# A change to a kernel

A Trainium2 kernel in raw Bass. Each change is traced through the code before it is run; then its result is given, and at the end why.

## The inputs

From the reference program:

~~~python
kernel_name = 'mk_lm_tower_d2_tok_ids256_r4_97fa5b'
~~~

The reference program's inputs, by name, type and shape:

~~~text
x: int32 [32, 512]
itok_BS_0_255: int32 [32, 512]
itok_BS_0_511: int32 [32, 512]
itok_BS_0_127: int32 [32, 512]
itok_BS_0_63: int32 [32, 512]
itok_BS_0_3: int32 [32, 512]
L0_tok_E_et: float32 [64, 16]
L0_tok_E_fc: float32 [64, 16]
L0_tok_E_sc: float32 [128, 16]
L0_tok_E_of: float32 [128, 16]
L0_tok_E_tt: float32 [64, 16]
L0_tok_E_rc: float32 [4, 16]
L0_tok_W: float32 [64, 96]
L0_tok_b: float32 [64]
L0_tok_gamma: float32 [64]
L0_tok_beta: float32 [64]
L0_attn_pre_g: float32 [64]
L0_attn_pre_b: float32 [64]
L0_attn_post_g: float32 [64]
L0_attn_post_b: float32 [64]
L0_attn_norm_w: float32 [2, 64]
L0_attn_inproj_w: float32 [2, 512, 64]
L0_attn_conv_w: float32 [2, 256, 1, 4]
L0_attn_conv_b: float32 [2, 256]
L0_attn_xproj_w: float32 [2, 48, 256]
L0_attn_dtproj_w: float32 [2, 256, 16]
L0_attn_dtproj_b: float32 [2, 256]
L0_attn_A_log: float32 [2, 256, 16]
L0_attn_D_param: float32 [2, 256]
L0_attn_outproj_w: float32 [2, 64, 256]
L0_attn_normf_w: float32 [64]
L0_ffn_Wg: float32 [8, 64]
L0_ffn_bg: float32 [8]
L0_ffn_W1: float32 [8, 256, 64]
L0_ffn_b1: float32 [8, 256]
L0_ffn_W2: float32 [8, 64, 256]
L0_ffn_b2: float32 [8, 64]
L1_attn_Wq: float32 [64, 64]
L1_attn_bq: float32 [64]
L1_attn_Wk: float32 [64, 64]
L1_attn_bk: float32 [64]
L1_attn_Wv: float32 [64, 64]
L1_attn_bv: float32 [64]
L1_attn_Wo: float32 [64, 64]
L1_attn_bo: float32 [64]
L1_ffn_gate_w: float32 [64, 16]
L1_ffn_gate_b: float32 [16]
L1_ffn_w1: float32 [16, 64, 128]
L1_ffn_b1: float32 [16, 128]
L1_ffn_w2: float32 [16, 128, 64]
L1_ffn_b2: float32 [16, 64]
L1_ffn_gamma: float32 [64]
L1_ffn_beta: float32 [64]
~~~

## The kernel

This version passes the check below. Parts that the changes do not touch are left out, as marked.

~~~python
from contextlib import ExitStack
import concourse.bass as bass
from concourse import mybir
ALU = mybir.AluOpType
ACT = mybir.ActivationFunctionType
F32 = mybir.dt.float32
BF16 = mybir.dt.bfloat16
I32 = mybir.dt.int32
AX = mybir.AxisListType.X
P = 128
CREDIT = 2
DEEP = 4
EPS = 1e-5
DROPPED = -1e30
def wait_all(eng, passed, *waits):
    for sem, value in waits:
        eng.wait_ge(sem, value)
    eng.sem_inc(passed, 1)
class Steps:
    def __init__(self, eng, sem, base, passed=None):
        self.eng, self.sem, self.base, self.n, self.passed = eng, sem, base, 0, passed
    def then(self, ins):
        ins.then_inc(self.sem, 1)
        self.n += 1
        if self.passed is not None:
            wait_all(self.eng, self.passed, (self.sem, self.base + self.n))
        else:
            self.eng.wait_ge(self.sem, self.base + self.n)
# ... lines 29 to 32 left out
        self.nc, self.t, self.B, self.S, self.D = nc, t, B, S, D
        self.T = S // P
        self.H = ctx.enter_context(nc.sbuf_tensor("H", [P, B, self.T, D], F32))
        self.kept_h = nc.dram_tensor("kept_h", [P, B, self.T, D], F32)
        self.ident = ctx.enter_context(nc.sbuf_tensor("ident", [P, P], F32))
        self.used = []
    def semaphore(self, ctx, name):
        sem = ctx.enter_context(self.nc.semaphore(name))
# ... lines 41 to 50 left out
    D = shape[-1]
    st.then(nc.vector.reduce_sum(total, x, axis=AX))
# ... lines 53 to 55 left out
    return nc.vector.reduce_sum(total, square, axis=AX)
def token_stage(net, X):
    nc, t, B, S, D, T = net.nc, net.t, net.B, net.S, net.D, net.T
# ... lines 59 to 65 left out
    with ExitStack() as ctx:
        def sb(name, shape, dt=F32):
            return ctx.enter_context(nc.sbuf_tensor(name, shape, dt))
        def sem(name):
            return net.semaphore(ctx, name)
# ... lines 71 to 87 left out
        rstd = sb("rstd", [P, NT])
        cen = sb("cen", SHAPE)
        sq = sb("sq", SHAPE)
        h = [sb(f"h{k}", SHAPE) for k in range(2)]
        z = [ctx.enter_context(nc.psum_tensor(f"z{k}", SHAPE, F32)) for k in range(2)]
        tab_ps = ctx.enter_context(nc.psum_tensor("tab_ps", [P, NK, D], F32))
        sum_ps = ctx.enter_context(nc.psum_tensor("sum_ps", [KW, 1], F32))
        loaded = sem("loaded")
        set_up = sem("set_up")
# ... lines 97 to 193 left out
            def normalise(p, k, turn, following=None):
                xr = X[:, bass.ds(p * 2, 2)].rearrange("p b t d -> p (b t) d")
                hr = h[k][:]
                st = Steps(dve, dve_step, p * STEPS, passed=dve_passed)
                dve.wait_ge(z_ready, p + 1)
                for n, (src, dst) in enumerate(((z[k][:], hr), (hr, xr), (xr, xr))):
                    centre_and_variance(nc, st, src, total[:], cen[:], sq[:], SHAPE).then_inc(var_ready, 1)
                    if following is not None and n < 2:
                        one_hot(*following, range(n * NK // 2, (n + 1) * NK // 2))
                    dve.wait_ge(rstd_ready, p * 3 + (n + 1))
                    if n == 0 and not (isinstance(turn, int) and turn == 0):
                        dve.wait_ge(h_kept[k], turn * 16)
                    st.then(nc.vector.tensor_tensor(dst, cen[:], rstd[:].unsqueeze(2).to_broadcast(SHAPE), ALU.mult))
                    if n == 2:
                        dve.sem_inc(x_scaled, 1)
                    if n == 0:
                        g, b = affine[:, n, :], affine[:, n + 1, :]
                        st.then(nc.vector.tensor_tensor(dst, dst, g.unsqueeze(1).to_broadcast(SHAPE), ALU.mult))
                        st.then(nc.vector.tensor_tensor(dst, dst, b.unsqueeze(1).to_broadcast(SHAPE), ALU.add))
                        dve.sem_inc(h_ready, 1)
                assert st.n == STEPS
# ... lines 215 to 226 left out
        def _(pe):
# ... lines 228 to 231 left out
            for tile in range(NK):
                last = nc.tensor.matmul(tab_ps[:, tile, :], emb[:, tile, :], weff[:, tile, :], start=True, stop=True)
            last.then_inc(tables_ready, 1)
            pe.wait_ge(table_split, 4)
            def project(p, k):
# ... lines 237 to 239 left out
                for m in range(NT):
                    for tile in range(NK):
                        for part in range(3):
                            last = nc.tensor.matmul(z[k][:, m, :], hot[k][:, tile, m * P:(m + 1) * P],
# ... lines 244 to 260 left out
RING = 8
# ... lines 262 to 264 left out
ON_POOL = (0, 4, 8, 12)
def states_in_order(NS):
    return [n for n in range(NS) if n not in ON_POOL] + list(ON_POOL)
def mamba_stage(net, X, layer):
    nc, t, B, S, D, T = net.nc, net.t, net.B, net.S, net.D, net.T
    NC, NS = t["m_A_log"].shape[2:4]
    R = t["m_dtproj_w"].shape[1]
# ... lines 272 to 276 left out
    BY_VECTOR = states_in_order(NS)[:NV]
    place = {n: j for j, n in enumerate(states_in_order(NS))}
    L = layer
    with ExitStack() as ctx:
        def sb(name, shape, dt=F32):
            return ctx.enter_context(nc.sbuf_tensor(f"m{L}_{name}", shape, dt))
        def sem(name):
            return net.semaphore(ctx, f"m{L}_{name}")
        def bank(name, *shape):
            return ctx.enter_context(nc.psum_tensor(f"m{L}_{name}", [P, *shape], F32))
# ... lines 287 to 302 left out
        sq = sb("sq", [P, T, D])
        ssq = sb("ssq", [P, T])
        rstd = sb("rstd", [P, T])
        xn = sb("xn", [P, T, 2, D])
        xT = sb("xT", [P, S + 3])
# ... lines 308 to 322 left out
        c_rows = [nc.dram_tensor(f"m{L}_c_rows{k}", [NP, S], F32) for k in range(2)]
# ... lines 324 to 330 left out
        Y = bank("Y", NC, S)
        dA = bank("dA", SLOTS, S)
        loaded, pads, w_step, weights_ready = sem("loaded"), sem("pads"), sem("w_step"), sem("weights_ready")
        decay_ready = sem("decay_ready")
        sq_ready, ssq_ready, var_eps, rstd_ready = sem("sq_ready"), sem("ssq_ready"), sem("var_eps"), sem("rstd_ready")
        xn_ready, xT_ps_ready, xT_ready = sem("xn_ready"), sem("xT_ps_ready"), sem("xT_ready")
# ... lines 337 to 350 left out
        def rows(eng, first, body):
            first()
            body(0, 0, False, True, True)
            with eng.Fori(0, B // 2 - 2) as i:
                for k in range(2):
                    body(i * 2 + (k + 1), 1 - k, True, True, True)
            body(B - 3, 1, True, True, True)
            body(B - 2, 0, True, True, False)
            body(B - 1, 1, True, False, False)
        LOADS = 12
        SCANS = NC * RING
        @block.sync
        def _(sp):
# ... lines 364 to 393 left out
            def first():
# ... lines 395 to 404 left out
        def _(pool):
# ... lines 406 to 446 left out
            def first():
# ... lines 448 to 469 left out
        def _(act):
# ... lines 471 to 482 left out
            def normalise(r):
                wait_all(act, act_passed, (rstd_ready, r + 1), (xT_ps_ready, r))
                for m in range(T):
                    last = nc.scalar.activation(xn[:, m], row(r)[:, m].unsqueeze(1).to_broadcast([P, 2, D]), ACT.Identity,
                                                scale=rstd[:, m:m + 1])
                last.then_inc(xn_ready, 1)
            def copy_xT(r):
                act.wait_ge(xT_ps_ready, r + 1)
                act.wait_ge(proj_ready, r * 4)
                nc.scalar.copy(xT[0:D, 2:S + 2], W1[0:D, :])
                nc.scalar.copy(xT[D:2 * D, 3:S + 3], W1[D:2 * D, :]).then_inc(xT_ready, 1)
            def stage(r, pieces):
                act.wait_ge(silu_done, r)
                for j in pieces:
                    act.wait_ge(proj_ready, r * 4 + (j + 1))
                    bias = conv_b[:, j:j + 1] if j < NC else 0.0
# ... lines 499 to 544 left out
            def first():
# ... lines 546 to 593 left out
        def _(dve):
# ... lines 595 to 660 left out
            def first():
# ... lines 662 to 691 left out
        def _(pe):
# ... lines 693 to 695 left out
            def transpose(r):
                pe.wait_ge(xn_ready, r + 1)
                pe.wait_ge(dt_ps_read, r * NC)
                for m in range(T):
                    last = nc.tensor.transpose(W1[:, m * P:(m + 1) * P], xn[:, m].rearrange("p a d -> p (a d)"), net.ident[:])
                last.then_inc(xT_ps_ready, 1)
            def project_u(r, c):
# ... lines 703 to 705 left out
                for pair in range(2):
                    last = nc.tensor.matmul((W0, W1)[c][:], w_u[:, pair, c * P:(c + 1) * P],
# ... lines 708 to 714 left out
            def project_ssm(r, k):
                pe.wait_ge(silu_done, r + 1)
                pe.wait_ge(staged, r * 4 + 4)
                for c in range(NC):
                    last = nc.tensor.matmul(W1[:], w_x[:, c, :], u[k][:, c, :], start=(c == 0), stop=(c == NC - 1))
# ... lines 720 to 741 left out
            def sum_state(r, n):
# ... lines 743 to 745 left out
                for c in range(NC):
                    last = nc.tensor.matmul(Y[:, c, :], net.ident[:], hC[place[n] % 2][:, c, :], start=(n == BY_VECTOR[0]),
                                            stop=False)
                last.then_inc(summed, 1)
            def sum_pool_state(r, n, c):
                j = ON_POOL.index(n)
                pe.wait_ge(pool_hc_ready, r * NP + (j + 1))
                last = nc.tensor.matmul(Y[:, c, :], net.ident[:], hC_pool[j % 2][:, c, :], start=False, stop=(n == ON_POOL[-1]))
                if c == NC - 1:
                    last.then_inc(pool_summed, 1)
            def output(r, more):
# ... lines 757 to 762 left out
                for m in range(T):
                    for c in range(NC):
                        last = nc.tensor.matmul(W0[:, m * D:(m + 1) * D], yg[:, c, m * P:(m + 1) * P], w_out[:, c, :],
                                                start=(c == 0), stop=(c == NC - 1))
                last.then_inc(out_ready, 1)
            def first():
# ... lines 769 to 811 left out
def mamba_end_stage(net, X):
    nc, t, B, S, D, T = net.nc, net.t, net.B, net.S, net.D, net.T
    G = 4 if B % 4 == 0 else 2
    GROUPS = B // G
    SHAPE = [P, G * T, D]
    with ExitStack() as ctx:
        def sb(name, shape, dt=F32):
            return ctx.enter_context(nc.sbuf_tensor(f"e_{name}", shape, dt))
        def sem(name):
            return net.semaphore(ctx, f"e_{name}")
# ... lines 822 to 824 left out
        total, rstd = sb("total", [P, G * T]), sb("rstd", [P, G * T])
        sq_x, sq = sb("sq_x", SHAPE), sb("sq", SHAPE)
        v, cen, w = sb("v", SHAPE), sb("cen", SHAPE), sb("w", SHAPE)
        kept = [sb(f"kept{k}", SHAPE) for k in range(2)]
        kept_loaded = [sem(f"kept_loaded{k}") for k in range(2)]
        loaded, set_up, dve_step, pool_step = sem("loaded"), sem("set_up"), sem("dve_step"), sem("pool_step")
# ... lines 831 to 835 left out
        def rows(tensor, i):
            return tensor[:, bass.ds(i * G, G)].rearrange("p b t d -> p (b t) d")
# ... lines 838 to 928 left out
def experts_stage(net, name, final_out):
    nc, t, B, S, D, T = net.nc, net.t, net.B, net.S, net.D, net.T
    E = t[f"{name}_gate"].shape[1]
# ... lines 932 to 935 left out
    RING = 4
    XC = 4
    EARLY = LEAD // PER
    PARTS = 3 * E
    F = D - 1
    final = final_out is not None
    with ExitStack() as ctx:
        def sb(n, shape, dt=F32):
            return ctx.enter_context(nc.sbuf_tensor(f"{name}_{n}", shape, dt))
        def sem(n):
            return net.semaphore(ctx, f"{name}_{n}")
        def bank(n, *shape):
            return ctx.enter_context(nc.psum_tensor(f"{name}_{n}", [P, *shape], F32))
# ... lines 949 to 959 left out
        both = sb("both", [P, D])
        half = sb("half", [P, T])
        total, rstd = sb("total", [P, T]), sb("rstd", [P, T])
        cen, sq = sb("cen", [P, T, D]), sb("sq", [P, T, D])
        xn = [sb(f"xn{k}", [P, T, 2, D]) for k in range(2)]
        x_kept = [sb(f"x_kept{k}", [P, T, D]) for k in range(2)]
        xT = [sb(f"xT{k}", [P, S]) for k in range(2)]
# ... lines 967 to 983 left out
        loaded, set_up, made = sem("loaded"), sem("set_up"), sem("made")
        ln_step, gate_step, out_step = sem("ln_step"), sem("gate_step"), sem("out_step")
        root_step, store_step = sem("root_step"), sem("store_step")
        var_ready, rstd_ready, xn_ready, x_kept_ready = sem("var_ready"), sem("rstd_ready"), sem("xn_ready"), sem("x_kept_ready")
        xT_ps_ready, xT_ready, gates_ready, gates_read = sem("xT_ps_ready"), sem("xT_ready"), sem("gates_ready"), sem("gates_read")
# ... lines 989 to 995 left out
        pool_passed, pe_passed, dve_passed = sem("pool_passed"), sem("pe_passed"), sem("dve_passed")
        block = ctx.enter_context(nc.Block())
        LOADS = 12 + 2 * final
        full, small = [P, T, D], [P, T, E]
# ... lines 1000 to 1003 left out
        def rows(eng, first, body):
            first()
            body(0, 0, False, True, True)
            with eng.Fori(0, B // 2 - 2) as i:
                for k in range(2):
                    body(i * 2 + (k + 1), 1 - k, True, True, True)
            body(B - 3, 1, True, True, True)
            body(B - 2, 0, True, True, False)
            body(B - 1, 1, True, False, False)
# ... lines 1013 to 1035 left out
        def _(pool):
# ... lines 1037 to 1048 left out
            def keep_x(r, k):
# ... lines 1050 to 1052 left out
                nc.gpsimd.tensor_copy(x_kept[k][:], xn[k][:, :, 0, :]).then_inc(x_kept_ready, 1)
            def store_row(r, k, turn):
# ... lines 1055 to 1058 left out
                if not (isinstance(turn, int) and turn == 0):
                    wait_all(pool, pool_passed, (stored[k], turn * 16))
# ... lines 1061 to 1065 left out
            def first():
# ... lines 1067 to 1090 left out
        def _(act):
            act.wait_ge(set_up, SET_UP)
            act.sem_inc(hid_ready, 2)
            def relu(r, i):
# ... lines 1095 to 1097 left out
                nc.scalar.activation(hid[i % RING][:], h_ps[i % 2][:], ACT.Relu).then_inc(hid_ready, 1)
            def copy_xT(r, k):
                act.wait_ge(xT_ps_ready, r + 1)
                if not (isinstance(r, int) and r < 2):
                    act.wait_ge(xc_ready, r * EP - EP)
                nc.scalar.copy(xT[k][0:F, :], front_ps[0:F, :])
                nc.scalar.copy(xT[k][D:D + F, :], front_ps[D:D + F, :]).then_inc(xT_ready, 1)
            def weigh(r):
                act.wait_ge(diff_ready, r + 1)
                nc.scalar.activation(prob[:, 0, :], prob[:, 0, :], ACT.Exp).then_inc(exp_ready, 1)
            def copy_combT(r, k):
# ... lines 1109 to 1112 left out
                nc.scalar.copy(combT16[k][0:PARTS, :], front_ps[0:PARTS, :]).then_inc(combT_ready, 1)
                nc.scalar.copy(combT[k][:], front_ps[0:PARTS, :]).then_inc(combT_ready, 1)
            def copy_yT(r):
                act.wait_ge(down_done, r * Q + (Q + RING))
                act.wait_ge(back_ready, r)
                nc.scalar.copy(yT[:], y_ps[:]).then_inc(yT_ready, 1)
            def first():
# ... lines 1120 to 1137 left out
        def _(dve):
            dve.wait_ge(loaded, 16 * LOADS)
            dve.wait_ge(set_up, SET_UP)
# ... lines 1141 to 1155 left out
            def centre(r):
                st = Steps(dve, ln_step, r * LN_STEPS, dve_passed)
                h = row_of_H(r)
                st.then(nc.vector.reduce_sum(total[:], h, axis=AX))
                st.then(nc.vector.scalar_tensor_tensor(cen[:], total[:].unsqueeze(2).to_broadcast(full), -1.0 / D, h,
                                                       ALU.mult, ALU.add))
            def variance(r):
                st = Steps(dve, ln_step, r * LN_STEPS + 2)
                st.then(nc.vector.tensor_tensor(sq[:], cen[:], cen[:], ALU.mult))
                nc.vector.reduce_sum(total[:], sq[:], axis=AX).then_inc(var_ready, 1)
            def normalise(r, k):
                dve.wait_ge(rstd_ready, r + 1)
                if not (isinstance(r, int) and r < 2):
                    dve.wait_ge(xT_ps_ready, r - 1)
                    if final:
                        dve.wait_ge(x_kept_ready, r - 1)
                shape = [P, T, 2, D]
                nc.vector.tensor_tensor(xn[k][:], cen[:].unsqueeze(2).to_broadcast(shape),
                                        rstd[:].unsqueeze(2).unsqueeze(3).to_broadcast(shape), ALU.mult).then_inc(xn_ready, 1)
# ... lines 1175 to 1181 left out
            def find_rest(r):
# ... lines 1183 to 1187 left out
                nc.vector.tensor_tensor(prob[:, 0, :], second, first_best, ALU.subtract).then_inc(diff_ready, 1)
# ... lines 1189 to 1203 left out
            def split(r):
# ... lines 1205 to 1208 left out
                st.then(nc.vector.tensor_tensor(parts[:, :, 2, :], comb[:], parts[:, :, 1, :], ALU.subtract))
                dve.sem_inc(parts_ready, 1)
            def scale_x(r, k, p):
                e = r * EP + p
                dve.wait_ge(c_ready, e + 1)
                if p == 0:
                    dve.wait_ge(xT_ready, r + 1)
                if not (isinstance(r, int) and r == 0 and p < XC):
                    dve.wait_ge(h_ready, (e - (XC - 1)) * PER)
                nc.vector.tensor_tensor(xc[p % XC][:], xT[k][:], c_ps[:], ALU.mult).then_inc(xc_ready, 1)
# ... lines 1219 to 1226 left out
            def centre_out(r):
                st = Steps(dve, out_step, r * OUT_STEPS)
                dve.wait_ge(back_taken, r + 1)
                dve.wait_ge(row_done, r)
                st.then(nc.vector.reduce_sum(total2[:], joined[:], axis=AX))
                st.then(nc.vector.scalar_tensor_tensor(cen2[:], total2[:].unsqueeze(2).to_broadcast(full), -1.0 / D, joined[:],
                                                       ALU.mult, ALU.add))
            def variance_out(r):
                st = Steps(dve, out_step, r * OUT_STEPS + 2)
                st.then(nc.vector.tensor_tensor(sq2[:], cen2[:], cen2[:], ALU.mult))
                nc.vector.reduce_sum(total2[:], sq2[:], axis=AX).then_inc(var2_ready, 1)
            def first():
                for r in range(2):
                    centre(r)
                    variance(r)
                    normalise(r, r)
                    dve.wait_ge(xn_ready, r + 1)
# ... lines 1244 to 1250 left out
            def body(r, k, back, more, norm):
                for i in range(Q):
# ... lines 1253 to 1262 left out
                    if norm and i == EXPERT_VECTOR["centre"]:
                        centre(r + 2)
                    if norm and i == EXPERT_VECTOR["variance"]:
                        variance(r + 2)
                    if norm and i == EXPERT_VECTOR["normalise"]:
                        normalise(r + 2, k)
# ... lines 1269 to 1277 left out
                    elif ahead % PER == 0 and more:
# ... lines 1279 to 1284 left out
            rows(dve, first, body)
        @block.tensor
        def _(pe):
            pe.wait_ge(loaded, 16 * LOADS)
            pe.wait_ge(set_up, SET_UP)
            pe.wait_ge(made, MADE)
            pe.sem_inc(down_done, RING)
            def turn_x(r, k):
                if isinstance(r, int) and r == 0:
                    wait_all(pe, pe_passed, (xn_ready, r + 1))
                else:
                    wait_all(pe, pe_passed, (combT_ready, r * 2), (xn_ready, r + 1))
                for m in range(T):
                    last = nc.tensor.transpose(front_ps[:, m * P:(m + 1) * P], xn[k][:, m].rearrange("p a d -> p (a d)"), net.ident[:])
                last.then_inc(xT_ps_ready, 1)
            def find_gates(r, k):
                if isinstance(r, int) and r == 0:
                    wait_all(pe, pe_passed, (xT_ready, r + 1))
                else:
                    wait_all(pe, pe_passed, (gates_read, r), (xT_ready, r + 1))
                    if not (isinstance(r, int) and r == 1):
                        wait_all(pe, pe_passed, (back_taken, r - 2))
                for m in range(T):
                    last = nc.tensor.matmul(back_ps[:, T * D + m * E:T * D + (m + 1) * E], xT[k][0:D, m * P:(m + 1) * P], w_gate[:],
                                            start=True, stop=True)
                last.then_inc(gates_ready, 1)
            def turn_weights(r):
                wait_all(pe, pe_passed, (xT_ready, r + 1), (parts_ready, r + 1))
                for m in range(T):
                    last = nc.tensor.matmul(front_ps[0:PARTS, m * P:(m + 1) * P], parts[:, m].rearrange("p a e -> p (a e)"),
                                            ident16[:], start=True, stop=True)
                last.then_inc(combT_ps_ready, 1)
# ... lines 1317 to 1322 left out
            def up(r, i):
# ... lines 1324 to 1328 left out
                for h in range(2):
                    last = nc.tensor.matmul(h_ps[i % 2][:, h, :], w1[h * D:(h + 1) * D, i, :], xc[p % XC][h * D:(h + 1) * D, :],
                                            start=True, stop=True)
                last.then_inc(h_ready, 1)
            def down(r, i):
# ... lines 1334 to 1337 left out
                for h in range(2):
                    last = nc.tensor.matmul(y_ps[h * D:(h + 1) * D, :], w2[:, i, h, :], hid[i % RING][:, h, :],
                                            start=(i == 0), stop=(i == Q - 1))
                last.then_inc(down_done, 1)
            def turn_y(r, k, rows_read):
                wait_all(pe, pe_passed, (back_taken, r), (gates_read, rows_read))
                wait_all(pe, pe_passed, (yT_ready, r + 1))
                for m in range(T):
                    y = back_ps[:, m * D:(m + 1) * D]
                    nc.tensor.matmul(y, yT[:, m * P:(m + 1) * P], both[:], start=True, stop=False)
                    last = nc.tensor.matmul(y, combT[k][:, m * P:(m + 1) * P], b2[:], start=False, stop=True)
                last.then_inc(back_ready, 1)
            def first():
                turn_x(0, 0)
# ... lines 1352 to 1355 left out
                turn_x(1, 1)
            def body(r, k, back, more, norm):
                for i in range(Q):
                    up(r, i)
                    if i % 2 == 1:
                        for j in (i - LAG - 1, i - LAG):
                            if j >= 0:
                                down(r, j)
                            elif back:
                                down(r - 1, j + Q)
                    if more and i == EXPERT_TENSOR["gates"]:
                        find_gates(r + 1, 1 - k)
                    if back and i == EXPERT_TENSOR["turn_y"]:
                        turn_y(r - 1, 1 - k, r + 2 if more else B)
                    if more and i == EXPERT_TENSOR["turn_weights"]:
                        turn_weights(r + 1)
                    ahead = i + LEAD
                    if ahead % PER == 0 and ahead < Q:
                        spread(r, k, ahead // PER)
                    elif ahead % PER == 0 and more:
                        spread(r + 1, 1 - k, (ahead - Q) // PER)
                    if norm and i == EXPERT_TENSOR["turn_x"]:
                        turn_x(r + 2, k)
                if not more:
                    for i in range(Q - LAG, Q):
                        down(r, i)
                    turn_y(r, k, B)
            rows(pe, first, body)
# ... lines 1384 to 1390 stand in the diff
        def sem(n):
# ... lines 1392 to 1447 stand in the diff
            nc.gpsimd.memset(xT[:], 1.0).then_inc(set_up, 1)
            for k in range(2):
                nc.gpsimd.memset(v[k][:], 1.0).then_inc(set_up, 1)
            pool.wait_ge(set_up, SET_UP)
            with pool.Fori(0, B) as r:
                wait_all(pool, pool_passed, (var_ready, r + 1))
                st = Steps(pool, pool_step, r)
                st.then(nc.gpsimd.tensor_scalar(rstd[:], total[:], 1.0 / D, EPS, ALU.mult, ALU.add))
                nc.gpsimd.tensor_tensor(rstd[:], rstd[:], half[:], ALU.pow).then_inc(rstd_ready, 1)
        @block.scalar
        def _(act):
# ... lines 1459 to 1505 stand in the diff
                st.then(nc.vector.reduce_sum(total[:], h, axis=AX))
                st.then(nc.vector.scalar_tensor_tensor(cen[:], total[:].unsqueeze(2).to_broadcast(full), -1.0 / D, h, ALU.mult, ALU.add))
            def variance(r):
                st = Steps(dve, ln_step, r * LN_STEPS + (LN_STEPS - 1))
                st.then(nc.vector.tensor_tensor(sq[:], cen[:], cen[:], ALU.mult))
                nc.vector.reduce_sum(total[:], sq[:], axis=AX).then_inc(var_ready, 1)
            def normalise(r):
# ... lines 1513 to 1523 stand in the diff
                nc.vector.tensor_tensor(o[:], ops[:, :, 0:D], factor[:].unsqueeze(2).to_broadcast(full), ALU.mult).then_inc(o_taken, 1)
                st.then(nc.vector.tensor_tensor(row_of_H(r), row_of_H(r), bo[:].unsqueeze(1).to_broadcast(full), ALU.add))
# ... lines 1526 to 1633 stand in the diff
        net = Net(nc, ctx, t, B, S, D)
        token_stage(net, net.H)
        net.clear_semaphores()
        for layer in range(2):
            mamba_stage(net, net.H, layer)
            net.clear_semaphores()
        mamba_end_stage(net, net.H)
        net.clear_semaphores()
        experts_stage(net, "f0", None)
        net.clear_semaphores()
        attention_stage(net)
        net.clear_semaphores()
        experts_stage(net, "f1", out)
        net.clear_semaphores()
def lay_out(i):
    import numpy as np
    def c(*a, axis=0):
        return np.concatenate([np.asarray(x) for x in a], axis)
    a = {k: np.asarray(v) for k, v in i.items()}
    t = {"ident": np.eye(P, dtype=np.float32)}
    for name, k in (("id_event", "x"), ("id_fault", "itok_BS_0_255"), ("id_syscall", "itok_BS_0_511"),
                    ("id_opcode", "itok_BS_0_127"), ("id_transition", "itok_BS_0_63"), ("id_result", "itok_BS_0_3")):
        t[name] = a[k]
    W = a["L0_tok_W"]
    D = W.shape[0]
    tables = [("et", 0, 0, 0), ("fc", 0, 16, 64), ("sc", 1, 0, 0), ("of", 2, 0, 0), ("tt", 3, 0, 0), ("rc", 3, 16, 64)]
    E = np.zeros((33, 4, P), np.float32)
    Wt = np.zeros((32, 4, D), np.float32)
    ids = np.full((P, 4), -1, np.float32)
    for n, (name, tile, row, col) in enumerate(tables):
# ... lines 1664 to 1679 left out
    R, NS = a["L0_attn_dtproj_w"].shape[2], a["L0_attn_A_log"].shape[2]
    bc = xp[:, R:]
    c_rows = bc[:, NS:][:, states_in_order(NS)]
    c_rows = c(c_rows, np.zeros_like(c_rows), axis=1)
    rows = c(c_rows, c_rows, c_rows, xp[:, :R], bc[:, :NS], axis=1).transpose(0, 2, 1)
    t |= {"m_in_w": c(inw, inw, axis=1), "m_norm_w": c(a["L0_attn_norm_w"], a["L0_attn_norm_w"], axis=1)[:, :, None],
          "m_conv_w": a["L0_attn_conv_w"][:, :, 0, :].transpose(0, 2, 1), "m_conv_b": channels(a["L0_attn_conv_b"]),
          "m_xproj_w": channels(rows), "m_dtproj_w": a["L0_attn_dtproj_w"].transpose(0, 2, 1),
          "m_dtproj_b": channels(a["L0_attn_dtproj_b"]), "m_A_log": channels(a["L0_attn_A_log"]),
          "m_D": channels(a["L0_attn_D_param"]), "m_out_w": channels(a["L0_attn_outproj_w"].transpose(0, 2, 1))}
    def experts(name, w1, b1, w2, b2, gate, gate_b):
        E, H, D = w1.shape
# ... lines 1692 to 1705 left out
    wq, wk, bq, bk = a["L1_attn_Wq"], a["L1_attn_Wk"], a["L1_attn_bq"], a["L1_attn_bk"]
    t |= {"a_wq": c(wq.T, bq[None]), "a_wk": c(wk.T, bk[None]), "a_wv": c(a["L1_attn_Wv"], a["L1_attn_bv"][:, None], axis=1),
          "a_wo": a["L1_attn_Wo"].T, "a_bo": a["L1_attn_bo"],
          "a_first": c(c(wq[0:1].T, bq[None, 0:1]), c(wk[0:1].T, bk[None, 0:1]), axis=1)}
    return {k: np.ascontiguousarray(v) for k, v in t.items()}
def kernel(**inputs):
# ... lines 1712 to 1717 left out
    B, S = inputs["x"].shape
    D = inputs["L0_tok_W"].shape[0]
# ... lines 1720 to 1722 left out
~~~

## The check

Each version is built for the chip and then run in the instruction-level simulator with its race detector on. The run must end, and the outputs must be finite and agree with the reference within bounds. A version can fail by a data race, a semaphore race, a deadlock, NaN or inf, wrong values, a read of memory that it has not written, or a refusal by the build. The simulator fills memory that was never written with NaN and refuses most reads of bytes that still belong to an earlier tile. The race detector takes semaphore waits and drains, with what follows from them, as order. Queue order serves between TensorE's matmuls and transposes, except in the row-tile case below; on another engine it does not order a compute instruction's write after an earlier compute instruction's read, whatever the distance. It also counts as data races, when nothing orders them, two engines on one PSUM bank and 32-partition quadrant, reads included; two matmuls from different row tiles of one tiling mode into one bank and quadrant; and two Pool instructions in which different Q7 cores both read or both write the same 16 partitions, the cores being counted from each operand's start partition. A wait on an engine's compute instruction covers its earlier compute instructions. Most reads of SBUF or PSUM bytes last written under another tensor's name are refused, padding included.

## Change 1, to the kernel above

~~~diff
--- before.py
+++ after.py
@@ -1384,7 +1384,8 @@
 def attention_stage(net):
     nc, t, B, S, D, T = net.nc, net.t, net.B, net.S, net.D, net.T
     SCALE = float(D) ** -0.5
-    RING = 4
+    F = D - 1
+    HALVES = T // 2
     with ExitStack() as ctx:
         def sb(n, shape, dt=F32):
             return ctx.enter_context(nc.sbuf_tensor(f"a_{n}", shape, dt))
@@ -1392,56 +1393,76 @@
             return net.semaphore(ctx, f"a_{n}")
         def bank(n):
             return ctx.enter_context(nc.psum_tensor(f"a_{n}", [P, S], F32))
-        wq = sb("wq", [D + 1, D])
-        wk = sb("wk", [D + 1, D])
-        wv = sb("wv", [D, D + 1])
+        wq, wq_last = sb("wq", [D, 2, D]), sb("wq_last", [F, D])
+        wk, wk_last = sb("wk", [P, 2, D]), sb("wk_last", [P, D])
+        wv, wv2 = sb("wv", [D, D + 1]), sb("wv2", [D, 2, D])
         wo = sb("wo", [D, D])
-        wvo = sb("wvo", [D + 1, D + 2])
+        wvo = sb("wvo", [P, D + 2])
+        first_last = sb("first_last", [P, 2])
         bo = sb("bo", [P, D])
         half = sb("half", [P, T])
         total, rstd = sb("total", [P, T]), sb("rstd", [P, T])
-        cen, sq, xn = sb("cen", [P, T, D]), sb("sq", [P, T, D]), sb("xn", [P, T, D])
-        xT = sb("xT", [D + 1, S])
-        qT = [sb(f"qT{k}", [D, S]) for k in range(2)]
-        kT = [sb(f"kT{k}", [D, S]) for k in range(2)]
+        cen, sq, xn = sb("cen", [P, T, D]), sb("sq", [P, T, D]), sb("xn", [P, T, 2, D])
+        xT = sb("xT", [P, S])
+        qT = [sb(f"qT{k}", [P, S]) for k in range(2)]
+        kT = [sb(f"kT{k}", [P, S]) for k in range(2)]
         v = [sb(f"v{k}", [P, T, D + 1]) for k in range(2)]
         mask = [sb(f"mask{k}", [P, T, 2]) for k in range(2)]
         mx, bias = sb("mx", [P, T]), sb("bias", [P, T])
-        p = [sb(f"p{k}", [P, S]) for k in range(RING)]
-        pT = [sb(f"pT{k}", [P, T, P]) for k in range(2)]
+        p = [sb(f"p{m}", [P, S]) for m in range(T)]
+        pT = [sb(f"pT{m}", [P, T, P]) for m in range(T)]
         factor = sb("factor", [P, T])
         o = sb("o", [P, T, D])
         s_ps = [bank(f"s_ps{k}") for k in range(2)]
         pT_ps = [bank(f"pT_ps{k}") for k in range(2)]
         o_ps = [bank(f"o_ps{k}") for k in range(2)]
         xk_ps, qv_ps = bank("xk_ps"), bank("qv_ps")
-        loaded, set_up, wvo_ps_ready, wvo_ready = sem("loaded"), sem("set_up"), sem("wvo_ps_ready"), sem("wvo_ready")
+        loaded, set_up, folded = sem("loaded"), sem("set_up"), sem("folded")
+        wvo_ps_ready, wvo_ready = sem("wvo_ps_ready"), sem("wvo_ready")
         ln_step, pool_step, end_step = sem("ln_step"), sem("pool_step"), sem("end_step")
         var_ready, rstd_ready, xn_ready = sem("var_ready"), sem("rstd_ready"), sem("xn_ready")
         xT_ps_ready, xT_ready = sem("xT_ps_ready"), sem("xT_ready")
-        q_ps_ready, q_ready, k_ps_ready, k_ready = sem("q_ps_ready"), sem("q_ready"), sem("k_ps_ready"), sem("k_ready")
+        qk_ps_ready, q_ready, k_ready = sem("qk_ps_ready"), sem("q_ready"), sem("k_ready")
         v_ps_ready, v_ready, mask_ready = sem("v_ps_ready"), sem("v_ready"), sem("mask_ready")
         s_ready, mx_ready, bias_ready, p_ready = sem("s_ready"), sem("mx_ready"), sem("bias_ready"), sem("p_ready")
         pT_ps_ready, pT_ready, o_ready, o_taken = sem("pT_ps_ready"), sem("pT_ready"), sem("o_ready"), sem("o_taken")
         pool_passed, pe_passed = sem("pool_passed"), sem("pe_passed")
         block = ctx.enter_context(nc.Block())
-        LOADS = 6
+        LOADS = 14
         SET_UP = 4
+        FOLDED = 6
         LN_STEPS = 3
         END_STEPS = 5
-        full = [P, T, D]
+        full, twice = [P, T, D], [P, T, 2, D]
         def row_of_H(r):
             return net.H[:, bass.ds(r, 1)].rearrange("p a t d -> p (a t) d")
         def v_of(ps):
             return ps[:, 0:T * (D + 2)].rearrange("p (t d) -> p t d", t=T)
+        def alternate(tile, h):
+            return tile.rearrange("p (c two) d -> p two c d", two=2)[:, h]
+        def rows(eng, one_row):
+            one_row(0, 0, 0)
+            one_row(1, 1, 1)
+            with eng.Fori(1, B // 2 - 1) as i:
+                for k in range(2):
+                    one_row(i * 2 + k, k)
+            one_row(B - 2, 0, B - 2)
+            one_row(B - 1, 1, B - 1)
         @block.sync
         def _(sp):
-            sp.dma_start(wq[:], t["a_wq"]).then_inc(loaded, 16)
-            sp.dma_start(wk[:], t["a_wk"]).then_inc(loaded, 16)
             sp.dma_start(wv[:], t["a_wv"]).then_inc(loaded, 16)
             sp.dma_start(wo[:], t["a_wo"]).then_inc(loaded, 16)
+            sp.dma_start(wq[0:F, 0], t["a_wq"][0:F]).then_inc(loaded, 16)
+            sp.dma_start(wq[F:D, 0], t["a_wq"][D:D + 1]).then_inc(loaded, 16)
+            sp.dma_start(wq_last[:], t["a_wq"][F].partition_broadcast(F)).then_inc(loaded, 16)
+            sp.dma_start(wk[D:D + F, 0], t["a_wk"][0:F]).then_inc(loaded, 16)
+            sp.dma_start(wk[D + F:2 * D, 0], t["a_wk"][D:D + 1]).then_inc(loaded, 16)
+            sp.dma_start(wk_last[D:D + F], t["a_wk"][F].partition_broadcast(F)).then_inc(loaded, 16)
+            for h in range(2):
+                sp.dma_start(wvo[h * D:h * D + F, D:D + 2], t["a_first"][0:F]).then_inc(loaded, 16)
+                sp.dma_start(wvo[h * D + F:h * D + D, D:D + 2], t["a_first"][D:D + 1]).then_inc(loaded, 16)
+            sp.dma_start(first_last[:], t["a_first"][F].partition_broadcast(P)).then_inc(loaded, 16)
             sp.dma_start(bo[:], t["a_bo"].partition_broadcast(P)).then_inc(loaded, 16)
-            sp.dma_start(wvo[:, D:D + 2], t["a_first"]).then_inc(loaded, 16)
         @block.gpsimd
         def _(pool):
             nc.gpsimd.memset(half[:], -0.5).then_inc(set_up, 1)
@@ -1459,47 +1480,65 @@
             act.wait_ge(set_up, SET_UP)
             act.wait_ge(loaded, 16 * LOADS)
             act.wait_ge(wvo_ps_ready, 1)
-            nc.scalar.copy(wvo[:, 0:D], qv_ps[0:D + 1, 0:D]).then_inc(wvo_ready, 1)
-            def front(r, k, m):
-                if m == 1:
-                    act.wait_ge(xT_ps_ready, r + 1)
-                    nc.scalar.copy(xT[0:D, :], xk_ps[0:D, :]).then_inc(xT_ready, 1)
-                if m == 2:
-                    act.wait_ge(q_ps_ready, r + 1)
-                    nc.scalar.copy(qT[k][:], qv_ps[0:D, :]).then_inc(q_ready, 1)
-                if m == 3:
-                    act.wait_ge(k_ps_ready, r + 1)
-                    nc.scalar.copy(kT[k][:], xk_ps[0:D, :]).then_inc(k_ready, 1)
-                    act.wait_ge(v_ps_ready, r + 1)
-                    nc.scalar.copy(v[k][:, :, 0:D], v_of(qv_ps)[:, :, 0:D]).then_inc(v_ready, 1)
-            def turned(r, m):
-                act.wait_ge(pT_ps_ready, r * T + (m + 1))
-                nc.scalar.copy(pT[m % 2][:], pT_ps[m % 2][:].rearrange("p (t q) -> p t q", t=T)).then_inc(pT_ready, 1)
+            nc.scalar.copy(wvo[:, 0:D], qv_ps[:, 0:D]).then_inc(wvo_ready, 1)
+            def copy_xT(r):
+                act.wait_ge(xT_ps_ready, r + 1)
+                for h in range(2):
+                    last = nc.scalar.copy(xT[h * D:h * D + F, :], xk_ps[h * D:h * D + F, :])
+                last.then_inc(xT_ready, 1)
+            def copy_qk(r, k):
+                act.wait_ge(qk_ps_ready, r + 1)
+                nc.scalar.copy(qT[k][:], qv_ps[:]).then_inc(q_ready, 1)
+                nc.scalar.copy(kT[k][:], xk_ps[:]).then_inc(k_ready, 1)
+            def copy_v(r, k):
+                act.wait_ge(v_ps_ready, r + 1)
+                for h, ps in enumerate((qv_ps, xk_ps)):
+                    last = nc.scalar.copy(alternate(v[k][:], h)[:, :, 0:D], v_of(ps)[:, 0:T // 2, 0:D])
+                last.then_inc(v_ready, 1)
+            def turned(h, i):
+                act.wait_ge(pT_ps_ready, h + 1)
+                for j in range(2):
+                    last = nc.scalar.copy(pT[2 * i + j][:], pT_ps[j][:].rearrange("p (t q) -> p t q", t=T))
+                last.then_inc(pT_ready, 1)
+            def exponents(h, i):
+                for j in range(2):
+                    m = 2 * i + j
+                    act.wait_ge(bias_ready, h * 2 + (j + 1))
+                    last = nc.scalar.activation(p[m][:], s_ps[j][:], ACT.Exp, bias=bias[:, m:m + 1], scale=SCALE)
+                last.then_inc(p_ready, 1)
             def one_row(r, k, number=None):
-                for m in range(T):
-                    if m >= 2:
-                        turned(r, m - 2)
-                    elif number != 0:
-                        turned(r - 1, m - 2 + T)
-                    act.wait_ge(bias_ready, r * T + (m + 1))
-                    nc.scalar.activation(p[m][:], s_ps[m % 2][:], ACT.Exp, bias=bias[:, m:m + 1], scale=SCALE).then_inc(p_ready, 1)
-                    if number != B - 1:
-                        front(r + 1, 1 - k, m)
-            for m in range(T):
-                front(0, 0, m)
-            one_row(0, 0, 0)
-            one_row(1, 1, 1)
-            with act.Fori(1, B // 2 - 1) as i:
-                for k in range(2):
-                    one_row(i * 2 + k, k)
-            one_row(B - 2, 0, B - 2)
-            one_row(B - 1, 1, B - 1)
-            for m in (T - 2, T - 1):
-                turned(B - 1, m)
+                h = r * HALVES
+                if number != 0:
+                    turned(h - 1, 1)
+                exponents(h, 0)
+                if number != B - 1:
+                    copy_xT(r + 1)
+                    copy_qk(r + 1, 1 - k)
+                turned(h, 0)
+                exponents(h + 1, 1)
+                if number != B - 1:
+                    copy_v(r + 1, 1 - k)
+            copy_xT(0)
+            copy_qk(0, 0)
+            copy_v(0, 0)
+            rows(act, one_row)
+            turned(B * HALVES - 1, 1)
         @block.vector
         def _(dve):
             dve.wait_ge(loaded, 16 * LOADS)
             dve.wait_ge(set_up, SET_UP)
+            st = Steps(dve, folded, 0)
+            st.then(nc.vector.tensor_tensor(wv2[:, :, 0:F], wv[:, 0:F].unsqueeze(1).to_broadcast([D, 2, F]),
+                                            wv[:, F:D].unsqueeze(1).to_broadcast([D, 2, F]), ALU.subtract))
+            st.then(nc.vector.tensor_copy(wv2[:, :, F:D], wv[:, D:D + 1].unsqueeze(1).to_broadcast([D, 2, 1])))
+            st.then(nc.vector.tensor_tensor(wq[0:F, 0], wq[0:F, 0], wq_last[:], ALU.subtract))
+            st.then(nc.vector.tensor_copy(wq[:, 1], wq[:, 0]))
+            st.then(nc.vector.tensor_tensor(wk[D:D + F, 0], wk[D:D + F, 0], wk_last[D:D + F], ALU.subtract))
+            st.then(nc.vector.tensor_copy(wk[D:P, 1], wk[D:P, 0]))
+            for h in range(2):
+                rows_h = wvo[h * D:h * D + F, D:D + 2]
+                st.then(nc.vector.tensor_tensor(rows_h, rows_h, first_last[h * D:h * D + F], ALU.subtract))
+            assert st.n == FOLDED + 2
             def centre(r):
                 st = Steps(dve, ln_step, r * LN_STEPS)
                 h = row_of_H(r)
@@ -1513,11 +1552,29 @@
                 dve.wait_ge(rstd_ready, r + 1)
                 if not (isinstance(r, int) and r == 0):
                     dve.wait_ge(xT_ps_ready, r)
-                nc.vector.tensor_tensor(xn[:], cen[:], rstd[:].unsqueeze(2).to_broadcast(full), ALU.mult).then_inc(xn_ready, 1)
+                nc.vector.tensor_tensor(xn[:], cen[:].unsqueeze(2).to_broadcast(twice),
+                                        rstd[:].unsqueeze(2).unsqueeze(3).to_broadcast(twice), ALU.mult).then_inc(xn_ready, 1)
+            def biases(h, i):
+                for j in range(2):
+                    m = 2 * i + j
+                    if j == 0:
+                        dve.wait_ge(s_ready, h + 1)
+                    nc.vector.reduce_max(mx[:, m:m + 1], s_ps[j][:], axis=AX).then_inc(mx_ready, 1)
+                for j in range(2):
+                    m = 2 * i + j
+                    dve.wait_ge(mx_ready, h * 2 + (j + 1))
+                    nc.vector.tensor_scalar(bias[:, m:m + 1], mx[:, m:m + 1], -SCALE, None, ALU.mult).then_inc(bias_ready, 1)
+            def find_mask(r, k):
+                dve.wait_ge(v_ps_ready, r + 1)
+                dve.wait_ge(v_ready, r + 1)
+                for h, ps in enumerate((qv_ps, xk_ps)):
+                    last = nc.vector.tensor_scalar(alternate(mask[k][:], h), v_of(ps)[:, 0:T // 2, D:D + 2], 0.0, None, ALU.not_equal)
+                last.then_inc(mask_ready, 1)
             def finish(r, k):
                 st = Steps(dve, end_step, r * END_STEPS)
                 ops = v_of(o_ps[k])
                 dve.wait_ge(o_ready, r + 1)
+                dve.wait_ge(mask_ready, r + 1)
                 st.then(nc.vector.reciprocal(factor[:], ops[:, :, D]))
                 st.then(nc.vector.tensor_tensor(factor[:], factor[:], mask[k][:, :, 0], ALU.mult))
                 st.then(nc.vector.tensor_tensor(factor[:], factor[:], mask[k][:, :, 1], ALU.mult))
@@ -1526,108 +1583,105 @@
                 dve.wait_ge(o_taken, r + 1)
                 st.then(nc.vector.tensor_tensor(row_of_H(r), row_of_H(r), o[:], ALU.add))
             def one_row(r, k, number=None):
-                for m in range(T):
-                    dve.wait_ge(s_ready, r * T + (m + 1))
-                    nc.vector.reduce_max(mx[:, m:m + 1], s_ps[m % 2][:], axis=AX).then_inc(mx_ready, 1)
-                    dve.wait_ge(mx_ready, r * T + (m + 1))
-                    nc.vector.tensor_scalar(bias[:, m:m + 1], mx[:, m:m + 1], -SCALE, None, ALU.mult).then_inc(bias_ready, 1)
-                    if m == 0:
-                        dve.wait_ge(v_ready, r + 1)
-                        nc.vector.tensor_scalar(mask[k][:], v_of(qv_ps)[:, :, D:D + 2], 0.0, None, ALU.not_equal).then_inc(mask_ready, 1)
-                        if number != B - 1:
-                            normalise(r + 1)
-                    more = number not in (B - 2, B - 1)
-                    if m == 1 and more:
-                        centre(r + 2)
-                    if m == 2 and more:
-                        variance(r + 2)
-                    if m == 3 and number != 0:
-                        dve.wait_ge(mask_ready, r)
-                        finish(r - 1, 1 - k)
-            centre(0)
-            variance(0)
-            normalise(0)
-            dve.wait_ge(xn_ready, 1)
-            centre(1)
-            variance(1)
-            one_row(0, 0, 0)
-            one_row(1, 1, 1)
-            with dve.Fori(1, B // 2 - 1) as i:
-                for k in range(2):
-                    one_row(i * 2 + k, k)
-            one_row(B - 2, 0, B - 2)
-            one_row(B - 1, 1, B - 1)
-            dve.wait_ge(mask_ready, B)
-            finish(B - 1, 1)
+                h = r * HALVES
+                more = number not in (B - 2, B - 1)
+                biases(h, 0)
+                if number not in (0, 1):
+                    finish(r - 2, k)
+                find_mask(r, k)
+                if more:
+                    centre(r + 2)
+                    variance(r + 2)
+                biases(h + 1, 1)
+                if more:
+                    normalise(r + 2)
+            for r in range(2):
+                centre(r)
+                variance(r)
+                normalise(r)
+                dve.wait_ge(xn_ready, r + 1)
+            rows(dve, one_row)
+            for r in (B - 2, B - 1):
+                finish(r, r % 2)
         @block.tensor
         def _(pe):
             pe.wait_ge(loaded, 16 * LOADS)
             pe.wait_ge(set_up, SET_UP)
-            nc.tensor.matmul(qv_ps[0:D + 1, 0:D], wv[:], wo[:], start=True, stop=True).then_inc(wvo_ps_ready, 1)
+            pe.wait_ge(folded, 2)
+            nc.tensor.matmul(qv_ps[:, 0:D], wv2[:].rearrange("p a d -> p (a d)"), wo[:], start=True, stop=True).then_inc(wvo_ps_ready, 1)
             pe.wait_ge(wvo_ready, 1)
-            pe.sem_inc(p_ready, CREDIT)
-            def front(r, k, m):
-                first = isinstance(r, int) and r == 0
-                if m == 1:
-                    wait_all(pe, pe_passed, (xn_ready, r + 1))
+            pe.wait_ge(folded, FOLDED + 2)
+            pe.sem_inc(p_ready, 1)
+            pe.sem_inc(pT_ready, 1)
+            def turn_x(r):
+                wait_all(pe, pe_passed, (xn_ready, r + 1))
+                if not (isinstance(r, int) and r == 0):
+                    wait_all(pe, pe_passed, (v_ready, r), (mask_ready, r))
+                for c in range(T):
+                    last = nc.tensor.transpose(xk_ps[:, c * P:(c + 1) * P], xn[:, c].rearrange("p a d -> p (a d)"), net.ident[:])
+                last.then_inc(xT_ps_ready, 1)
+            def project_qk(r):
+                wait_all(pe, pe_passed, (xT_ready, r + 1))
+                nc.tensor.matmul(qv_ps[:], wq[:].rearrange("p a d -> p (a d)"), xT[0:D, :], start=True, stop=True)
+                nc.tensor.matmul(xk_ps[:], wk[D:P].rearrange("p a d -> p (a d)"), xT[D:P, :], start=True, stop=True).then_inc(qk_ps_ready, 1)
+            def project_v(r):
+                wait_all(pe, pe_passed, (q_ready, r + 1), (k_ready, r + 1))
+                for c in range(T):
+                    h = c % 2 * D
+                    last = nc.tensor.matmul(v_of((qv_ps, xk_ps)[c % 2])[:, c // 2, :], xT[h:h + D, c * P:(c + 1) * P], wvo[h:h + D], start=True, stop=True)
+                last.then_inc(v_ps_ready, 1)
+            def scores(h, k, i):
+                wait_all(pe, pe_passed, (p_ready, h + 1))
+                for j in range(2):
+                    m = 2 * i + j
+                    last = nc.tensor.matmul(s_ps[j][:], qT[k][j * D:(j + 1) * D, m * P:(m + 1) * P], kT[k][j * D:(j + 1) * D, :],
+                                            start=True, stop=True)
+                last.then_inc(s_ready, 1)
+            def turn(h, i):
+                wait_all(pe, pe_passed, (p_ready, h + 2), (pT_ready, h + 1))
+                for j in range(2):
                     for c in range(T):
-                        last = nc.tensor.transpose(xk_ps[0:D, c * P:(c + 1) * P], xn[:, c, :], net.ident[:])
-                    last.then_inc(xT_ps_ready, 1)
-                if m == 2:
-                    if first:
-                        wait_all(pe, pe_passed, (xT_ready, r + 1))
-                    else:
-                        wait_all(pe, pe_passed, (xT_ready, r + 1), (mask_ready, r))
-                    nc.tensor.matmul(qv_ps[0:D, :], wq[:], xT[:], start=True, stop=True).then_inc(q_ps_ready, 1)
-                    nc.tensor.matmul(xk_ps[0:D, :], wk[:], xT[:], start=True, stop=True).then_inc(k_ps_ready, 1)
-                if m == 3:
-                    wait_all(pe, pe_passed, (q_ready, r + 1))
+                        last = nc.tensor.transpose(pT_ps[j][:, c * P:(c + 1) * P], p[2 * i + j][:, c * P:(c + 1) * P], net.ident[:])
+                last.then_inc(pT_ps_ready, 1)
+            def values(r, k, i, first):
+                wait_all(pe, pe_passed, (pT_ready, r * HALVES + (i + 2)))
+                if i == 0:
+                    wait_all(pe, pe_passed, (v_ready, r + 1))
+                    if not first:
+                        wait_all(pe, pe_passed, (o_taken, r - 1))
+                for m in range(2 * i, 2 * i + 2):
                     for c in range(T):
-                        last = nc.tensor.matmul(v_of(qv_ps)[:, c, :], xT[:, c * P:(c + 1) * P], wvo[:], start=True, stop=True)
-                    last.then_inc(v_ps_ready, 1)
-            def turn(m):
-                for c in range(T):
-                    last = nc.tensor.transpose(pT_ps[m % 2][:, c * P:(c + 1) * P], p[m][:, c * P:(c + 1) * P], net.ident[:])
-                last.then_inc(pT_ps_ready, 1)
-            def values(r, k, m, first):
-                wait_all(pe, pe_passed, (pT_ready, r * T + (m + 1)))
-                if m == 0:
-                    if first:
-                        wait_all(pe, pe_passed, (v_ready, r + 1))
-                    else:
-                        wait_all(pe, pe_passed, (v_ready, r + 1), (o_taken, r - 1))
-                for c in range(T):
-                    last = nc.tensor.matmul(v_of(o_ps[k])[:, m, 0:D + 1], pT[m % 2][:, c, :], v[k][:, c, :],
-                                            start=(c == 0), stop=(c == T - 1))
-                if m == T - 1:
+                        last = nc.tensor.matmul(v_of(o_ps[k])[:, m, 0:D + 1], pT[m][:, c, :], v[k][:, c, :],
+                                                start=(c == 0), stop=(c == T - 1))
+                if i == 1:
                     last.then_inc(o_ready, 1)
             def one_row(r, k, number=None):
+                h = r * HALVES
+                more = number != B - 1
                 wait_all(pe, pe_passed, (q_ready, r + 1), (k_ready, r + 1))
-                for m in range(T):
-                    wait_all(pe, pe_passed, (p_ready, r * T + (m + 1)))
-                    nc.tensor.matmul(s_ps[m % 2][:], qT[k][:, m * P:(m + 1) * P], kT[k][:], start=True, stop=True).then_inc(s_ready, 1)
-                    if m >= 2 or number != 0:
-                        turn((m - 2) % T)
-                    if m >= 3:
-                        values(r, k, m - 3, number in (0, 1))
-                    elif number != 0:
-                        values(r - 1, 1 - k, m - 3 + T, False)
-                    if number != B - 1:
-                        front(r + 1, 1 - k, m)
-            for m in range(T):
-                front(0, 0, m)
-            one_row(0, 0, 0)
-            one_row(1, 1, 1)
-            with pe.Fori(1, B // 2 - 1) as i:
-                for k in range(2):
-                    one_row(i * 2 + k, k)
-            one_row(B - 2, 0, B - 2)
-            one_row(B - 1, 1, B - 1)
-            for m in range(3):
-                if m < 2:
-                    pe.wait_ge(p_ready, B * T + (m + 1))
-                    turn(m - 2 + T)
-                values(B - 1, 1, m - 3 + T, False)
+                scores(h, k, 0)
+                if number != 0:
+                    turn(h - 1, 1)
+                if more:
+                    turn_x(r + 1)
+                if number != 0:
+                    values(r - 1, 1 - k, 0, number in (1, 2))
+                if more:
+                    project_qk(r + 1)
+                scores(h + 1, k, 1)
+                turn(h, 0)
+                if number != 0:
+                    values(r - 1, 1 - k, 1, False)
+                if more:
+                    project_v(r + 1)
+            turn_x(0)
+            project_qk(0)
+            project_v(0)
+            rows(pe, one_row)
+            last_row = B - 1
+            turn(B * HALVES - 1, 1)
+            for i in range(2):
+                values(last_row, 1, i, False)
 def tower(nc, t, out):
     B, S, D = out.shape
     with ExitStack() as ctx:
~~~

### Trace

1. Hunks in order.
 - Constants: `RING` goes; `F = D - 1` and `HALVES = T // 2` come.
 - Buffers: `wq` [D,2,D], `wk` [P,2,D], `wq_last`, `wk_last`, `wv2`, `first_last`, `wvo` [P,D+2], `xn` [P,T,2,D]; `xT`, `qT`, `kT` on 128 partitions; `pT` one per m.
 - Semaphores: `folded` and `qk_ps_ready` replace `q_ps_ready` and `k_ps_ready`. `LOADS = 14`.
 - `sp`: 14 loads.
 - ACT: `copy_xT`, `copy_qk`, `copy_v`, `turned`, `exponents` in halves.
 - DVE: fold steps, doubled `normalise`, `biases`, `find_mask`, `finish` moved to two rows later.
 - PE: row-tiled `scores`, `project_qk`, `project_v`; `turn` and `values` by half. `T` = 4, `D` = 64, `P` = 128 and `S` = 512 fit the shapes.

2. Set-up counts. Loads: wv, wo, three for wq, three for wk, four in the h loop, first_last, bo = 14, equal to `LOADS`. Memsets: half, xT, two v = 4. Fold steps: 2 + 2 + 2 + 2 = 8, equal to `FOLDED + 2`. PE waits `folded` 2 before it reads `wv2`, and 8 before it reads `wq`, `wk` and `wvo`. DVE alone raises `folded` and waits after each step.

3. Is every byte read also written? `wk` rows 0-63 are never written, but only `wk[D:P]` is read; row 127 is loaded by `wk[D + F:2 * D, 0]` and copied to half 1. `wvo` columns 0-63 come from ACT on 128 partitions, columns 64-65 from the four loads. `xT` rows 63 and 127 keep the memset 1.0, because `copy_xT` writes 0-62 and 64-126. `v` column 64 keeps 1.0. The DVE subtraction on `wvo` touches columns 64-65 only, apart from ACT's bytes.

4. Does dropping feature 63 keep the values? Centred rows sum to zero, so xn_63 = -sum of the others, and weight row f becomes W_f - W_63 with the bias on the ones row. `wv2` does this along columns, so `wv2.T @ wo` gives 63 differences and the bias row, twice. The `a_first` columns are treated alike. Values agree up to rounding. `not_equal` against 0.0 would need an exact zero to react.

5. PSUM. Eight banks: two each of s, pT and o, plus xk and qv. Do different row tiles meet in one bank? `scores` sends j=0 (rows 0-63) to `s_ps[0]` and j=1 (rows 64-127) to `s_ps[1]`. `project_qk` sends rows 0-63 to qv and rows 64-127 to xk. `project_v` sends even c to qv from `h=0`, odd c to xk from `h=64`. None meet. `v_of` ends at column 264 < 512. Slot c//2 in bank c%2 matches `alternate`: c = 2·slot + h.

6. qv/xk lifetime. `turn_x(r)` waits `v_ready` r and `mask_ready` r, which cover ACT and DVE reads for row r-1. `project_qk` waits `xT_ready`, so xk has been read; qv was released by the wait in `turn_x`. `project_v` waits `q_ready` and `k_ready`. `find_mask` waits `v_ready` r+1, so ACT and DVE do not read these banks together.

7. PE and ACT counts, row 0. The credit makes `p_ready` 1: `scores(0)` waits 1. `exponents(0)` gives 2: `scores(1)` and `turn(0)` wait 2. `pT_ready` credit is 1: `turn(0)` waits 1, `turned(0)` gives 2. Row 1 (h=2): `scores(2)` waits 3, given by `exponents(1)`; `turn(1,1)` waits 3 and 2; `values(0,..,0)` waits 2; `turn(2,0)` waits 4 and 3, the latter from `turned(1)`; `values(0,..,1)` waits 3. Last: `turn(2B-1)` waits `p_ready` 2B+1 = credit + 2B, and `values(B-1,..,1)` waits `pT_ready` 2B+1, also reached.

8. Buffer reuse. `p[2..3]` is rewritten by `exponents(h+1,1)` after bias, hence after `scores(h+1)`, which PE issues after `turn(h-1,1)`. `p[0..1]` was turned in the previous row, before `scores(h)`. `pT[0..1]` is rewritten after `turn(h,0)`, which follows `values(r-1,..,0)`. `pT[2..3]` is rewritten after the next row's `turn(h+1,1)`, which follows `values(r-1,..,1)`. `v[1-k]` is rewritten after `project_v(r+1)`, behind both `values(r-1)`. `qT` and `kT` go through `qk_ps_ready`; `xT` through `turn_x(r+1)`, behind `project_v(r)`. A wait on a later PE instruction covers these.

9. Removed waits: could `s_ps` be overwritten early? `scores(h+1)` waits `p_ready` h+2, after both exponentials, each after its bias; the biases follow both `reduce_max` in DVE order. In `biases` only j=0 waits `s_ready`, but that increment sits on the second matmul, so it covers both.

10. DVE write after own read. `normalise(r+2)` reads `cen`; the next row's `centre(r+3)` writes it with no `xn_ready` wait. Is that open? `biases` of the next row waits `mx_ready` on `reduce_max` instructions issued after the normalise, so it has completed. In `first`-time set-up the explicit `xn_ready` wait closes it. `mx` column reuse is covered by the `mx_ready` wait of the other half. `total` and `sq` are covered through `rstd_ready`. The pool's rewrite of `rstd` waits `var_ready`, later in DVE order than the previous normalise. `xn` is protected from PE by `xT_ps_ready` r.

11. `finish` two rows late. Row 2 finishes row 0 with k=0: `o_ready` 1 came from `values(0,..,1)` in PE's row 1. `mask[k]` is rewritten by `find_mask(r,k)` only after `finish(r-2,k)`, whose `Steps` waits end after the mask reads. `o_ps[k]`: `values(R)` waits `o_taken` R-1, which is `finish(R-2)`. For R=1 in the loop, number is None, and the wait is for 0, harmless. R=B-1 waits B-2, given by `finish(B-3)` in the last DVE row. The tail finishes B-2 and B-1 with parity 0 and 1. Five end steps are still issued per row.

12. Deadlock in a middle row. PE: `scores(h)`, `turn(h-1)`, then `turn_x(r+1)` needs `mask_ready` r+1. DVE reaches that after `biases(h,0)` and `finish(r-2)`, fed by the previous PE row. ACT performs `turned(h-1)`, `exponents(h,0)`, then waits `turn_x`. `project_qk` needs ACT's xT copy; `scores(h+1)` needs `exponents(h)`, already done. DVE's `normalise(r+2)` needs `xT_ps_ready` r+2, from `turn_x(r+1)` of this row. In set-up, `normalise(1)` needs `turn_x(0)`, which needs xn 0, the completed folds and ACT's `wvo_ready`. No cycle.

13. Legality. Compute operands start at partition 0 or 64; DVE pairs share a start quadrant. The single-partition rows 63 and 127 are written by DMA alone. The matmuls have N ≤ 512 and M ≤ 128, and both operands share their row start. GpSimd touches SBUF only. Growth is chiefly 4 KiB of `pT` and 1 KiB of `xn`; the total is not formed here.

14. The riskiest new accesses are the paired row-tile matmuls and the unguarded-looking `cen` rewrite. The first is closed by `(qv_ps, xk_ps)[c % 2]` and `s_ps[j]`, the second by `dve.wait_ge(mx_ready, h * 2 + (j + 1))`. No fault was found; the forecast is a pass.

Verdict before the run: it passes the check (chance of passing: 87 in 100).

### Result

The version passed the check. It also gave the right result on a Trainium2 chip.

## Why change 1 passed

A near version failed with a data race:

~~~text
PsumBankConflict: PSUM bank conflict (core 0): PE WRITE(a_qv_ps) and the earlier PE WRITE(a_qv_ps) both use PSUM bank 7, partitions 0-31, and nothing orders them: the earlier instruction is PE instruction #7693 and engine PE is only synchronized with PE instructions through #7692. PSUM collision: two Tensor Engine matmuls from different row tiles (stationary operands at SBUF partitions 0 and 64, tiling mode 64x128) write the same PSUM bank quadrant (partitions 0-127 and 0-127) without ordering. The PE array runs different row tiles of one tiling mode concurrently; on trn2 this is NRT error 1004 (PSUM_COLLISION) at 4 or more fp32 columns per matmul and silently wrong sums at 1-2 columns.
[cut]
~~~

From that version to this one:

~~~diff
--- before.py
+++ after.py
@@ -1439,4 +1439,6 @@
         def v_of(ps):
             return ps[:, 0:T * (D + 2)].rearrange("p (t d) -> p t d", t=T)
+        def alternate(tile, h):
+            return tile.rearrange("p (c two) d -> p two c d", two=2)[:, h]
         def rows(eng, one_row):
             one_row(0, 0, 0)
@@ -1491,5 +1493,7 @@
             def copy_v(r, k):
                 act.wait_ge(v_ps_ready, r + 1)
-                nc.scalar.copy(v[k][:, :, 0:D], v_of(qv_ps)[:, :, 0:D]).then_inc(v_ready, 1)
+                for h, ps in enumerate((qv_ps, xk_ps)):
+                    last = nc.scalar.copy(alternate(v[k][:], h)[:, :, 0:D], v_of(ps)[:, 0:T // 2, 0:D])
+                last.then_inc(v_ready, 1)
             def turned(h, i):
                 act.wait_ge(pT_ps_ready, h + 1)
@@ -1564,5 +1568,7 @@
                 dve.wait_ge(v_ps_ready, r + 1)
                 dve.wait_ge(v_ready, r + 1)
-                nc.vector.tensor_scalar(mask[k][:], v_of(qv_ps)[:, :, D:D + 2], 0.0, None, ALU.not_equal).then_inc(mask_ready, 1)
+                for h, ps in enumerate((qv_ps, xk_ps)):
+                    last = nc.vector.tensor_scalar(alternate(mask[k][:], h), v_of(ps)[:, 0:T // 2, D:D + 2], 0.0, None, ALU.not_equal)
+                last.then_inc(mask_ready, 1)
             def finish(r, k):
                 st = Steps(dve, end_step, r * END_STEPS)
@@ -1611,5 +1617,5 @@
                 wait_all(pe, pe_passed, (xn_ready, r + 1))
                 if not (isinstance(r, int) and r == 0):
-                    wait_all(pe, pe_passed, (k_ready, r))
+                    wait_all(pe, pe_passed, (v_ready, r), (mask_ready, r))
                 for c in range(T):
                     last = nc.tensor.transpose(xk_ps[:, c * P:(c + 1) * P], xn[:, c].rearrange("p a d -> p (a d)"), net.ident[:])
@@ -1617,13 +1623,11 @@
             def project_qk(r):
                 wait_all(pe, pe_passed, (xT_ready, r + 1))
-                if not (isinstance(r, int) and r == 0):
-                    wait_all(pe, pe_passed, (v_ready, r), (mask_ready, r))
                 nc.tensor.matmul(qv_ps[:], wq[:].rearrange("p a d -> p (a d)"), xT[0:D, :], start=True, stop=True)
                 nc.tensor.matmul(xk_ps[:], wk[D:P].rearrange("p a d -> p (a d)"), xT[D:P, :], start=True, stop=True).then_inc(qk_ps_ready, 1)
             def project_v(r):
-                wait_all(pe, pe_passed, (q_ready, r + 1))
+                wait_all(pe, pe_passed, (q_ready, r + 1), (k_ready, r + 1))
                 for c in range(T):
                     h = c % 2 * D
-                    last = nc.tensor.matmul(v_of(qv_ps)[:, c, :], xT[h:h + D, c * P:(c + 1) * P], wvo[h:h + D], start=True, stop=True)
+                    last = nc.tensor.matmul(v_of((qv_ps, xk_ps)[c % 2])[:, c // 2, :], xT[h:h + D, c * P:(c + 1) * P], wvo[h:h + D], start=True, stop=True)
                 last.then_inc(v_ps_ready, 1)
             def scores(h, k, i):
~~~

The most fragile place is `project_v`. Its stationary operand `xT[h:h + D, ...]` starts at partition 0 for even c and at 64 for odd c, and every output covers 128 partitions.

In the near version all four matmuls wrote `v_of(qv_ps)[:, c, :]`. Two row tiles therefore met in one bank with no wait between them. The message names `a_qv_ps`, bank 7, starts 0 and 64, mode 64x128. The pair is likely two neighbouring c, since the matmuls of `project_v` are the only ones that put both starts into that tensor.

Here `v_of((qv_ps, xk_ps)[c % 2])[:, c // 2, :]` keeps partition start 0 in `qv_ps` and start 64 in `xk_ps`. These are the same tiles that `project_qk` uses for each bank. The rule is stated by the message and by the Trainium skill's PSUM page: row tiles of one mode may not write one bank and quadrant at the same time.

Using `xk_ps` for values needs two further guards. `project_v` waits `(k_ready, r + 1)`, so ACT has finished copying the keys. `turn_x` waits `(v_ready, r), (mask_ready, r)` before its transposes overwrite the bank. `copy_v` and `find_mask` read both banks, and `alternate` puts slot c // 2 back at position c.

The trace in hindsight. The forecast was right. Step 5 decided it: it assigned each row tile of `scores`, `project_qk` and `project_v` its own bank. Step 6 closed the reuse of both banks through `k_ready`, `v_ready` and `mask_ready`. One step has false words. Step 13: "rows 63 and 127 are written by DMA alone". Rows 63 and 127 of `xT` come from the Pool memset, row 127 of `wk[D:P, 1]` from a DVE copy, and columns 0 to 63 of those rows in `wvo` from ACT. The recounts of loads (14), folds (8), column 264 and the last waits (2B+1) hold. The pass settles the space total that step 13 left open, and the rounding doubt of step 4 for the test's inputs.

To carry over. When a change splits matmuls between stationary operands at partitions 0 and 64, list the output bank of each and check that unordered ones from different row tiles of one tiling mode never share a bank and quadrant. If a second bank is taken over for this, check that its earlier readers are waited for and that its next writer waits for the new readers.
